# A change to a kernel

A Trainium2 kernel in raw Bass. Each change is traced through the code before it is run; then its result is given, and at the end why.

## The inputs

From the reference program:

~~~python
kernel_name = 'mk_adj_resnorm_d1_adj_r2_4d28b4'
_drawn_inputs = setup_inputs
def setup_inputs(seed: int=0):
    np.random.seed(seed)
    _w = jnp.asarray
    def _rec_inputs():
        import jax
        import jax.numpy as jnp
        _gk = jax.random.key(seed)
        x = -0.0002928 + 1 * jax.random.normal(jax.random.fold_in(_gk, 1), (8, 1024, 256), jnp.float32)
        _a = jax.random.bernoulli(jax.random.fold_in(_gk, 2), 0.0078125, (8, 1024, 1024))
        adj = _a
        return (x, adj)
    x, adj = _rec_inputs()
    def _L0_gnn_setup():
        import jax, jax.numpy as jnp
        import numpy as np
        QUERY_DIM = 256
        HEADS = 4
        DIM_HEAD = 64
        INNER = HEADS * DIM_HEAD
        B, N = (4, 1024)
        key = jax.random.key(seed)
        ks = jax.random.split(key, 6)
        s = 1.0 / np.sqrt(QUERY_DIM)
        x = jax.random.normal(ks[0], (B, N, QUERY_DIM), dtype=jnp.float32)
        adjacency_mask = jax.random.randint(ks[1], (B, N, N), 0, 2) > 0
        Wq = jax.random.normal(ks[2], (QUERY_DIM, INNER), dtype=jnp.float32) * s
        Wk = jax.random.normal(ks[3], (QUERY_DIM, INNER), dtype=jnp.float32) * s
        Wv = jax.random.normal(ks[4], (QUERY_DIM, INNER), dtype=jnp.float32) * s
        Wo = jax.random.normal(ks[5], (INNER, QUERY_DIM), dtype=jnp.float32) * (1.0 / np.sqrt(INNER))
        bo = jnp.zeros((QUERY_DIM,), dtype=jnp.float32)
        return {'x': x, 'adjacency_mask': adjacency_mask, 'Wq': Wq, 'Wk': Wk, 'Wv': Wv, 'Wo': Wo, 'bo': bo}
    _L0_gnn_all = _L0_gnn_setup()
    _L0_gnn_in = {k: v for k, v in _L0_gnn_all.items() if k in ('Wq', 'Wk', 'Wv', 'Wo', 'bo')}
    del _L0_gnn_all
    return {'x': x, 'adj': adj, 'L0_gnn_Wq': _L0_gnn_in['Wq'], 'L0_gnn_Wk': _L0_gnn_in['Wk'], 'L0_gnn_Wv': _L0_gnn_in['Wv'], 'L0_gnn_Wo': _L0_gnn_in['Wo'], 'L0_gnn_bo': _L0_gnn_in['bo']}
def setup_inputs(seed=0):
    import zlib
    import numpy as np
    out = dict(_drawn_inputs(seed))
    spreads = {'L0_gnn_bo': (0.0, 0.1)}
    factors = {}
    for name, (base, spread) in spreads.items():
        noise = np.random.default_rng([zlib.crc32(name.encode()), seed]).standard_normal(out[name].shape)
        drawn = base * np.exp(spread * noise) if base else spread * noise
        out[name] = jnp.asarray(drawn.astype(out[name].dtype))
    for name, factor in factors.items():
        out[name] = (out[name] * factor).astype(out[name].dtype)
    return out
~~~

## The kernel

This version passes the check below. Parts that the changes do not touch are left out, as marked.

~~~python
from contextlib import ExitStack
import concourse.bass as bass
from concourse import mybir
F32 = mybir.dt.float32
F32R = mybir.dt.float32r
BF16 = mybir.dt.bfloat16
U8 = mybir.dt.uint8
ALU = mybir.AluOpType
ACT = mybir.ActivationFunctionType
AX_X = mybir.AxisListType.X
P = 128
HALF = 512
COLUMNS = (slice(0, 64), slice(64, 128))
BIG = 2.0 ** 80
BATCHES = 8
EPS = 1e-5
def phase_order(pp, first=False, last=False):
    end = last and pp == 1
    extra = {
        0: {1: [("prj", 1), ("prj", 2)], 2: [("split", 0)], 3: [("v", 2), ("v", 3)], 5: [("o", 0), ("prj", 3)], 6: [("conv", 0)],
            7: [("o", 1), ("prj_early", 0), ("split", 1)]},
        1: {0: [("conv", 1)], 1: [("prj", 1), ("prj", 2)], 2: [("dev", 0)], 3: [("o", 2), ("o", 3)], 4: [("conv", 2)],
            5: [("prj", 3), ("prj_early", 0), ("dev", 1), ("scale", 0)], 6: [("scale", 2), ("conv", 3)],
            7: [("v", 0), ("v", 1), ("scale", 4), ("scale", 6)]},
    }[pp]
    after = {0: {6: [("st", 0)]}, 1: {0: [("st", 1)], 1: [("agg", 0)], 4: [("st", 2), ("st", 3)], 5: [("agg", 1)]}}[pp]
    if first:
        extra = {0: [("conv", 3)], 1: [("prj", 0), ("prj", 1), ("prj", 2), ("split_w", 0)], 3: [("v", 3)], 5: [("prj", 3), ("split", 0)],
                 6: [("conv", 0)], 7: [("prj_early", 0), ("split", 1)]}
        after = {}
    if end:
        extra = {1: [("o", 2), ("o", 3)], 2: [("dev", 0)], 3: [("dev", 1)], 4: [("scale", 0), ("scale", 2)], 5: [("scale", 4), ("scale", 6)]}
        after = {0: [("st", 1)], 1: [("agg", 0)], 2: [("st", 2), ("st", 3), ("agg", 1)]}
    blocks = []
    for n in range(8):
        order = [("mt", 0), ("max", (-1, 0)), ("max", (-1, 1))] if first and n == 0 else []
        if n == 0:
            attention = [("att_before", 6), ("att_before", 7)]
        elif end and n > 4:
            attention = [("att", n - 1)]
        else:
            attention = [("att", n - 2), ("att", n - 1)] if n % 2 == 0 else []
        if end and n == 7:
            order += [("s", (n, 0)), ("s", (n, 1)), ("norm_own", 0)] + attention
        else:
            order += [("max", (n, 0)), ("s", (n, 0)), ("s", (n, 1)), ("max", (n, 1))]
            if n % 4 == 1:
                order.append(("norm", n // 4))
            order += attention
        if n % 4 == 0:
            order.append(("raw", 0 if n else 1))
        order += after.get(n, [])
        if n % 4 == row_sums_at(end):
            order.append(("l", 0 if n > 4 else 1))
        items = extra.get(n, [])
        if n % 4 == 3 and not (end and n == 7):
            place = len([kind for kind, _ in items if kind == "o"])
            items = items[:place] + [("mt", n // 4 + 1)] + items[place:]
        order += items
        blocks.append(order)
    return blocks
def row_sums_at(end):
    return 1 if end else 2
ORDERS = [phase_order(0), phase_order(1)]
FIRST_ORDER = phase_order(0, first=True)
LAST_ORDERS = [phase_order(0, last=True), phase_order(1, last=True)]
def blocks_of(b, pp):
    if b == pp == 0:
        return FIRST_ORDER
    return (LAST_ORDERS if b == BATCHES - 1 else ORDERS)[pp]
def steps_of(b, pp):
    return [step for block in blocks_of(b, pp) for step in block]
PROLOGUE = [("prj", 0), ("prj", 1), ("max", (3, 0)), ("keep", 0), ("keep", 1), ("conv", 1), ("max", (4, 0)), ("prj", 2), ("keep", 2), ("max", (5, 0)),
            ("max", (6, 0)), ("prj", 3), ("keep", 3), ("max", (3, 1)), ("max", (4, 1)), ("conv", 2), ("v", 0), ("max", (5, 1)),
            ("v", 1), ("max", (6, 1)), ("v", 2)]
FIRST_MAXIMA = [(n - 3, a) for kind, (n, a) in [step for step in PROLOGUE if step[0] == "max"]]
UNITS = ((0, 0), (1, 0), (1, 1), (0, 1))
BANKS_OF = {"s": 2, "max": 2, "prj": 1, "prj_early": 1, "mt": 1, "v": 1, "o": 1, "l": 1, "norm": 1, "norm_own": 1}
class BankRing:
    def __init__(self, banks):
        self.banks, self.n, self.held = banks, 0, [None] * len(banks)
    def skip(self, kind):
        self.n += BANKS_OF.get(kind, 0)
    def take(self, kind, idx, b, pp):
        got = []
        for part in range(BANKS_OF[kind]):
            k = self.n % len(self.banks)
            got.append((self.banks[k], self.held[k]))
            self.held[k] = (kind, (*idx, part) if BANKS_OF[kind] == 2 else idx, b, pp)
            self.n += 1
        return got
def masked_attention_residual_norm(nc, xt, x, adj, adjt, wq, wk, wv, wo, bo, out):
    B, N, D = x.shape
    H = 4
    DH = D // H
    PAIRS = H // 2
    T = N // P
    KT = D // P
    SCALE = DH ** -0.5
    RING = 4
    WARM = 9
    assert B == BATCHES and T == 8 and KT == 2 and DH == 64 and PAIRS == 2 and N == 2 * HALF
    xt_v = xt.rearrange("b (k p) n -> b p k n", p=P)
    x_v = x.rearrange("b (t p) d -> b p t d", p=P)
    out_v = out.rearrange("b (t p) d -> b p t d", p=P)
    adj_v = adj.rearrange("b (c t p) n -> b c p t n", p=P, t=2)
    adjt_v = adjt.rearrange("b (c t p) n -> b c p t n", p=P, t=2)
    w_v = [w.rearrange("(k p) n -> p k n", p=P) for w in (wq, wk, wv, wo)]
    with ExitStack() as ctx:
        def sb(name, shape, dt=F32):
            return ctx.enter_context(nc.sbuf_tensor(name, shape, dt))
        def psum(name, shape):
            return ctx.enter_context(nc.psum_tensor(name, shape, F32))
        def sem(name):
            return ctx.enter_context(nc.semaphore(name))
        w_sb = [sb(f"w{n}", [P, KT, D]) for n in ("q", "k", "v", "o")]
        bias_row = sb("bias_row", [P, D])
        ident = sb("ident", [P, P])
        ones = sb("ones", [P, DH])
        eps = sb("eps", [P, 1])
        two = sb("two", [P, 1])
        sel = sb("sel", [P, P], F32R)
        sel_col = sb("sel_col", [P, 1])
        sel_t = sb("sel_t", [P, T // 2])
        place = sb("place", [P, T // 2])
        place_t = sb("place_t", [P, T // 2, 2])
        mrow = sb("mrow", [P, 2, HALF], F32R)
        xt_sb = sb("xt_sb", [P, KT, N])
        x_parts = [sb(f"x_{part}", [P, KT, N], F32R) for part in ("hi", "lo")]
        w_parts = [[sb(f"w{n}_{part}", [P, KT, D], F32R) for part in ("hi", "lo")] for n in ("q", "k", "v")]
        adj_u8 = [sb(f"adj_u8_{i}", [P, 2, N], U8) for i in range(3)]
        mask_n = sb("mask_n", [P, T, N], BF16)
        mask_t = sb("mask_t", [P, T, N], U8)
        staged = [sb(f"staged{i}", [P, 4, N], F32R) for i in range(2)]
        hi = [[t[:, 0], t[:, 2]] for t in staged]
        lo = [[t[:, 1], t[:, 3]] for t in staged]
        plain = sb("plain", [P, 2, N])
        v_sb = sb("v_sb", [P, T, D])
        probs = [sb(f"probs{i}", [P, 2, 2, HALF]) for i in range(RING)]
        psums = sb("psums", [P, 2, 2, HALF])
        raw = sb("raw", [P, 2, HALF])
        ot = sb("ot", [P, PAIRS, N])
        sums = sb("sums", [P, N])
        rsum = sb("rsum", [P, N])
        y = sb("y", [P, T, D])
        mx = sb("mx", [P, T, 2, 2])
        m = sb("m", [P, P])
        stats = sb("stats", [P, T, 6])
        mv = sb("mv", [P, T, 2])
        near = sb("near", [P, T])
        var = sb("var", [P, T])
        newton_t = sb("newton_t", [P, T])
        rstd = sb("rstd", [P, T])
        shift = sb("shift", [P, T])
        all_banks = [psum(f"ps{i}", [P, HALF]) for i in range(7)]
        ot_ps = psum("ot_ps", [P, HALF])
        names = ("wq_in wk_in wv_in wo_in bias_in xt_first wq2_in wk2_in xt0_in xt1_in adj_in0 adj_in1 adj_in2 mask0_in mask1_in mask2_in mask3_in x0_in x1_in out0_st out1_st w_pool "
                 "ident_set const_set sel_set st_full pv_done ot_out max_full mt_full prj_full prj_out v_full l_full o_full "
                 "masked max_red m_done mrow_done lo_done n_done half_done l_copied r_near newton weighed y_sum y_stat y_aggr "
                 "pair_done xh_done xl_done wh_done wl_done y_rstd y_tail tail_done y_done p_ready hi_done v_ready conv near_done sum_done xb_done")
        S = {n: sem(n) for n in names.split()}
        w_in = [S["wq_in"], S["wk_in"], S["wv_in"], S["wo_in"]]
        xt_in = [S["xt0_in"], S["xt1_in"]]
        adj_in = [S[f"adj_in{i}"] for i in range(3)]
        mask_in = [S[f"mask{c}_in"] for c in range(4)]
        x_in, out_st = [S["x0_in"], S["x1_in"]], [S["out0_st"], S["out1_st"]]
        def n_unit(s, n, a, h):
            return s * 32 + (4 * n + 2 * a + h + 1)
        def n_tile(s, n):
            return s * T + (n + 1)
        def n_max(s, i, a, h):
            if s == 0 and i < T // 2:
                return 2 * FIRST_MAXIMA.index((i, a)) + h + 1
            return s * 32 + (4 * i + 2 * a + h + 1)
        def n_half(s, f):
            return s * 2 + (f + 1)
        def n_sum(s, n):
            return s * 14 + (n // 4) * 7 + (n % 4) * 2 + 1
        def n_prj(s, k):
            return s * 4 + (k + 1)
        def n_four(b, c):
            return b * 4 + (c + 1)
        def max_of(s, n):
            return s + (n + 5) // T, (n + 5) % T
        def block_before(s, n):
            return (s, n - RING) if n >= RING else (s - 1, n - RING + T)
        def bank_free(kind, idx, b, pp):
            s = b * 2 + pp
            if kind == "s":
                return S["p_ready"], n_unit(s, *idx)
            if kind == "max":
                n, a, h = idx
                return S["max_red"], n_max(*max_of(s, n), a, h)
            if kind == "mt":
                return S["mrow_done"], n_half(s, idx)
            if kind == "prj":
                return S["prj_out"], n_prj(s + 1, idx)
            if kind == "prj_early":
                return S["prj_out"], n_prj(s + 2, idx)
            if kind == "v":
                return S["v_ready"], n_four(b + 1 if pp else b, idx)
            if kind == "l":
                return S["l_copied"], n_half(s - idx, idx)
            if kind == "norm":
                return S["n_done"], n_half(s - 1, idx)
            if kind == "norm_own":
                return S["n_done"], n_half(s, idx)
            return S["y_sum"], n_four(b - 1, idx)
        def present(kind, idx, pp, first, last):
            if kind == "prj":
                return not last or pp == 0
            if kind == "prj_early":
                return not last
            if kind == "mt":
                return not (last and pp == 1 and idx == 2)
            if kind == "max":
                return not (last and pp == 1 and idx[0] >= 3)
            if kind == "v":
                return not (last and pp == 1)
            if kind in ("att_before", "norm") or kind in ("l", "raw") and idx == 1:
                return not (first and pp == 0)
            if kind == "split":
                return not last
            if kind in ("o", "st", "agg", "dev", "scale"):
                return not first
            return True
        def drive(body):
            for b in range(B):
                body(b, b % 2, b == 0, b == B - 1)
        block = ctx.enter_context(nc.Block())
        @block.sync
        def _(sp):
            def load_adj(b, c):
                n = n_four(b, c) - 1
                if n >= 3:
                    sp.wait_ge(S["conv"], n - 2)
                sp.dma_start(adj_u8[n % 3][:], adj_v[b, c]).then_inc(adj_in[n % 3], 16)
            def load_mask(b, c):
                if b > 0:
                    sp.wait_ge(S["masked"], n_unit(b * 2 - 1, 4 + c, 1, 1))
                sp.dma_start(mask_t[:, 2 * c:2 * c + 2], adjt_v[b, c]).then_inc(mask_in[c], 16)
            def load_xt(b, f):
                if b == 1:
                    sp.wait_ge(S["prj_full"], n_prj(1, 2 * f + 1))
                    sp.wait_ge(S["v_full"], n_four(0, 2 * f + 1))
                elif b > 1:
                    sp.wait_ge(S["xl_done"], n_half(b - 2, f))
                fs = slice(f * HALF, (f + 1) * HALF)
                sp.dma_start(xt_sb[:, :, fs], xt_v[b][:, :, fs]).then_inc(xt_in[f], 16)
            def store(b, f):
                sp.wait_ge(S["y_done"], b * T + (T // 2) * (f + 1))
                h = slice(f * T // 2, (f + 1) * T // 2)
                sp.dma_start(out_v[b][:, h], y[:, h]).then_inc(out_st[f], 16)
            def load_x(b, f):
                if b > 0:
                    store(b - 1, f)
                    sp.wait_ge(out_st[f], b * 16)
                h = slice(f * T // 2, (f + 1) * T // 2)
                sp.dma_start(y[:, h], x_v[b][:, h]).then_inc(x_in[f], 16)
            def body(b, par, first, last):
                if first:
                    load_xt(1, 1)
                if not last:
                    for c in range(1 if first else 0, 3):
                        load_adj(b + 1, c)
                if b + 2 < B:
# ... lines 267 to 298 left out
            for c in range(4):
                if c < 2:
                    sp.wait_ge(S["y_done"], (B - 1) * T + 2 * c + 2)
                else:
                    sp.wait_ge(S["tail_done"], 2 * c - 2)
                h = slice(2 * c, 2 * c + 2)
# ... lines 305 to 308 left out
        def _(pe):
            ring = BankRing(all_banks)
            def take(kind, idx, b, pp):
                banks = []
                for bank, before in ring.take(kind, idx, b, pp):
                    if before is not None:
                        pe.wait_ge(*bank_free(*before))
                    banks.append(bank)
                return banks
# ... lines 318 to 332 left out
            def attend_tile(s, n, a):
                pp, j, f = s % 2, 2 * (n % 4) + a, n // 4
                if j == 0 and s + f > 0:
                    pe.wait_ge(S["ot_out"], n_half(s, f) - 1)
                if a == 0 and pp == 0 and f == 0:
                    pe.wait_ge(S["v_ready"], n_four(s // 2, n))
                pe.wait_ge(S["p_ready"], n_unit(s, n, a, 1))
                for h in range(2):
                    c = (pp * 2 + h) * DH
                    last = nc.tensor.matmul(ot_ps[h * DH:(h + 1) * DH], v_sb[:, j, c:c + DH], probs[n % RING][:, h, a],
                                            start=(j == 0), stop=(j == T - 1))
                return last
            def attend(s, n):
                attend_tile(s, n, 0)
                attend_tile(s, n, 1).then_inc(S["pv_done"], 1)
            def maxima(s, i, a, banks):
                r = s % 2
                if i == 0:
                    pe.wait_ge(S["hi_done"], n_prj(s, 1 + a))
                if i == T // 2:
                    pe.wait_ge(S["hi_done"], n_prj(s, 3))
                for h in range(2):
                    own = slice(h * DH, (h + 1) * DH)
                    nc.tensor.matmul(banks[h][:], hi[r][0][own, i * P:(i + 1) * P], hi[r][1][own, a * HALF:(a + 1) * HALF],
                                     start=True, stop=True).then_inc(S["max_full"], 1)
            def rows(s, f, bank):
                pe.wait_ge(S["m_done"], n_half(s, f) * 2)
                nc.tensor.matmul(bank[:, 0:P], m[:], ident[:], start=True, stop=True).then_inc(S["mt_full"], 1)
            def first_project(pp, k, bank, late=None):
                which, f = UNITS[k]
                for kt in range(KT):
                    if kt and late is not None:
                        pe.wait_ge(late, 16)
                    for half in COLUMNS:
                        last = nc.tensor.matmul(bank[half], w_sb[which][:, kt, pp * P + half.start:pp * P + half.stop],
                                                xt_sb[:, kt, f * HALF:(f + 1) * HALF], start=(kt == 0), stop=(kt == KT - 1))
                last.then_inc(S["prj_full"], 1)
# ... lines 370 to 382 left out
            def values(c, bank):
                xh, xl = x_parts
                wh, wl = w_parts[2]
                terms = ((xh, wh), (xh, wl), (xl, wh))
                for t in range(2):
                    j = 2 * c + t
                    for n, (tokens, weights) in enumerate(terms):
                        for kt in range(KT):
                            last = nc.tensor.matmul(bank[:, t * D:(t + 1) * D], tokens[:, kt, j * P:(j + 1) * P], weights[:, kt, :],
                                                    start=(n == kt == 0), stop=(n == 2 and kt == KT - 1))
                last.then_inc(S["v_full"], 1)
            def first_values(c, bank):
                for t in range(2):
                    j = 2 * c + t
                    for kt in range(KT):
                        for half in COLUMNS:
                            last = nc.tensor.matmul(bank[half, t * D:(t + 1) * D], xt_sb[:, kt, j * P + half.start:j * P + half.stop],
                                                    w_sb[2][:, kt, :], start=(kt == 0), stop=(kt == KT - 1))
                last.then_inc(S["v_full"], 1)
            def row_sums(s, f, bank):
                pe.wait_ge(S["sum_done"], n_sum(s, 4 * f + 3))
                for h in range(2):
                    last = nc.tensor.matmul(bank[h * DH:(h + 1) * DH, :], ones[:], psums[:, h, f], start=True, stop=True)
                last.then_inc(S["l_full"], 1)
            def output(c, bank):
                for t in range(2):
                    i = 2 * c + t
                    for kt in range(KT):
                        for half in COLUMNS:
                            last = nc.tensor.matmul(bank[half, t * D:(t + 1) * D], ot[:, kt, i * P + half.start:i * P + half.stop],
                                                    w_sb[3][:, kt, :], start=(kt == 0), stop=(kt == KT - 1))
                last.then_inc(S["o_full"], 1)
            def body(b, par, first, last):
                for pp in range(2):
                    s = b * 2 + pp
                    for kind, idx in steps_of(b, pp):
# ... lines 419 to 433 left out
                        if kind == "s":
                            scores(s, *idx, banks)
                        elif kind == "max":
                            maxima(*max_of(s, idx[0]), idx[1], banks)
                        elif kind == "mt":
# ... lines 439 to 460 left out
            for kind, idx in PROLOGUE:
# ... lines 462 to 464 left out
                if kind == "prj":
                    if idx == 1:
                        pe.wait_ge(S["wk_in"], 16)
                    if idx == 2:
                        pe.wait_ge(xt_in[1], 16)
                    first_project(0, idx, banks[0], xt_in[0] if idx == 0 else None)
                elif kind == "v":
                    if idx == 0:
                        pe.wait_ge(S["wv_in"], 16)
                    first_values(idx, banks[0])
                else:
                    maxima(0, idx[0] - 3, idx[1], banks)
            pe.wait_ge(S["wo_in"], 16)
# ... lines 478 to 480 left out
            drive(body)
            end = 2 * B - 1
            sums_at = [take("l", 1, B, 0)[0][:, 0:HALF // 2] for _ in range(2)]
            def add_sums(part, start=False, stop=False):
                for c in range(2):
                    for h in range(2):
                        last = nc.tensor.matmul(sums_at[c][h * DH:(h + 1) * DH], ones[:], part[:, h, c * HALF // 2:(c + 1) * HALF // 2],
                                                start=start, stop=stop)
                    if stop:
                        last.then_inc(S["l_full"], 1)
            attend_tile(end, T - 1, 0)
            add_sums(probs[(T - 1) % RING][:, :, 0], start=True)
            pe.wait_ge(S["p_ready"], n_unit(end, T - 1, 1, 1))
            add_sums(probs[(T - 1) % RING][:, :, 1])
            bank, = take("o", 0, B, 0)
            pe.wait_ge(S["n_done"], n_half(end, 0))
            output(0, bank)
            pe.wait_ge(S["sum_done"], n_sum(end, 5))
            add_sums(psums[:, :, 1])
            pe.wait_ge(S["pair_done"], 1)
            add_sums(psums[:, :, 0], stop=True)
            attend_tile(end, T - 1, 1).then_inc(S["pv_done"], 1)
            for c in range(1, 4):
                bank, = take("o", c, B, 0)
# ... lines 505 to 508 left out
        def _(dve):
            ring = BankRing(all_banks)
            def mask(s, n, a, banks):
                j, f = 2 * (n % 4) + a, n // 4
                if s % 2 == 0 and f == 0 and a == 0:
                    dve.wait_ge(mask_in[n], 16 * (s // 2 + 1))
                for h in range(2):
                    dve.wait_ge(S["st_full"], n_unit(s, n, a, h))
                    nc.vector.scalar_tensor_tensor(out=banks[h][:], in0=mask_t[:, j, f * HALF:(f + 1) * HALF], scalar=-1.0, in1=banks[h][:],
                                                   op0=ALU.add, op1=ALU.add).then_inc(S["masked"], 1)
            def sum_pair():
                both = probs[6 % RING]
                dve.wait_ge(S["l_full"], n_half(2 * B - 1, 0))
                nc.vector.tensor_tensor(out=psums[:, :, 0], in0=both[:, :, 0], in1=both[:, :, 1], op=ALU.add).then_inc(S["pair_done"], 1)
            def maxima(s, i, a, banks):
# ... lines 524 to 526 left out
                for h in range(2):
                    dve.wait_ge(S["max_full"], n_max(s, i, a, h))
                    nc.vector.tensor_tensor_reduce(
                        out=banks[h][:], in0=banks[h][:], in1=mask_n[:, i, a * HALF:(a + 1) * HALF], scale=1.0,
                        scalar=-3.0e38, op0=ALU.add, op1=ALU.max, accum_out=mx[:, i, h, a:a + 1]).then_inc(S["max_red"], 1)
                if i % 4 == 3 and a == 1:
                    f = i // 4
# ... lines 534 to 536 left out
                    for at in (0, DH):
                        nc.vector.tensor_reduce(m[:, at:at + T], mx[:, 4 * f:4 * f + 4], AX_X, ALU.max).then_inc(S["m_done"], 1)
            def rows(s, f, bank):
                dve.wait_ge(S["mt_full"], n_half(s, f))
                rows = slice(0, DH + T)
                nc.vector.tensor_tensor(out=mrow[rows, f % 2].rearrange("p (t q) -> p t q", q=P),
                                        in0=bank[rows, 0:P].rearrange("p (a q) -> p a q", a=1).to_broadcast([DH + T, T // 2, P]),
                                        in1=place[rows].to_broadcast([DH + T, T // 2, P]),
                                        op=ALU.mult).then_inc(S["mrow_done"], 1)
            def normalise(s, f, bank):
                if s >= 2:
                    dve.wait_ge(S["o_full"], n_four(s // 2 - 1, 2 * f + 1))
                dve.wait_ge(S["weighed"], n_half(s, f))
                dve.wait_ge(S["newton"], n_half(s, f) * 2)
                nc.vector.tensor_tensor(out=ot[:, s % 2, f * HALF:(f + 1) * HALF], in0=bank[:], in1=raw[:, f], op=ALU.mult).then_inc(S["n_done"], 1)
            def residual(b, c, bank):
                dve.wait_ge(S["xb_done"], b * 2 + c // 2 + 1)
                dve.wait_ge(S["o_full"], n_four(b, c))
                ys = y[:, 2 * c:2 * c + 2, :]
                nc.vector.tensor_tensor(out=ys, in0=bank[:].rearrange("p (t d) -> p t d", t=2), in1=ys,
                                        op=ALU.add).then_inc(S["y_sum"], 1)
            def statistics(b, c):
                dve.wait_ge(S["y_sum"], n_four(b, c))
                for t in range(2 * c, 2 * c + 2):
                    nc.vector.bn_stats(stats[:, t, :], y[:, t, :]).then_inc(S["y_stat"], 1)
            def aggregate(b, tiles):
                dve.wait_ge(S["y_stat"], b * T + tiles.stop)
                for t in range(T)[tiles]:
                    nc.vector.bn_aggr(mv[:, t, :], stats[:, t, :]).then_inc(S["y_aggr"], 1)
            def finish(tiles, count):
                def link(n):
                    dve.wait_ge(S["y_tail"], count * 4 + n)
                v, r, t = var[:, tiles], near[:, tiles], newton_t[:, tiles]
                nc.vector.tensor_scalar(v, mv[:, tiles, 1], EPS, None, ALU.add).then_inc(S["y_tail"], 1)
                dve.wait_ge(S["near_done"], 4 * B + 2 * count)
                nc.vector.tensor_tensor(out=t, in0=r, in1=r, op=ALU.mult).then_inc(S["y_tail"], 1)
                link(2)
                nc.vector.scalar_tensor_tensor(out=t, in0=t, scalar=-0.5, in1=v, op0=ALU.mult, op1=ALU.mult).then_inc(S["y_tail"], 1)
                link(3)
                nc.vector.scalar_tensor_tensor(out=rstd[:, tiles], in0=t, scalar=1.5, in1=r, op0=ALU.add, op1=ALU.mult).then_inc(S["y_tail"], 1)
                link(4)
            def scale(tiles):
                for t in range(T)[tiles]:
                    nc.vector.tensor_scalar(y[:, t, :], y[:, t, :], mv[:, t, 0:1], rstd[:, t:t + 1],
                                            ALU.subtract, ALU.mult).then_inc(S["tail_done"], 1)
            def body(b, par, first, last):
                for pp in range(2):
                    s = b * 2 + pp
                    for kind, idx in steps_of(b, pp):
                        if not present(kind, idx, pp, first, last):
                            ring.skip(kind)
                            continue
                        banks = [bank for bank, _ in ring.take(kind, idx, b, pp)] if kind in BANKS_OF else []
                        if kind == "s":
                            mask(s, *idx, banks)
                        elif kind == "max":
                            maxima(*max_of(s, idx[0]), idx[1], banks)
                        elif kind == "mt":
# ... lines 595 to 612 left out
            nc.vector.tensor_reduce(sel_col[:], sel_t[:], AX_X, ALU.add).then_inc(S["sel_set"], 1)
            nc.vector.tensor_reduce(place[:], place_t[:], AX_X, ALU.add).then_inc(S["sel_set"], 1)
            dve.wait_ge(S["sel_set"], 4)
            nc.vector.tensor_copy(sel[:], sel_col[:].to_broadcast([P, P])).then_inc(S["sel_set"], 1)
            nc.vector.tensor_scalar(place[:], place[:], -1.0, None, ALU.mult).then_inc(S["sel_set"], 1)
            dve.wait_ge(S["sel_set"], 6)
            for kind, idx in PROLOGUE:
                if kind not in BANKS_OF:
                    continue
                banks = [bank for bank, _ in ring.take(kind, idx, -1, 1)]
                if kind == "max":
                    maxima(0, idx[0] - 3, idx[1], banks)
            drive(body)
# ... lines 626 to 641 left out
            for c in range(1, 4):
                if c > 1:
                    residual(B - 1, c, out_banks[c])
                statistics(B - 1, c)
                aggregate(B - 1, slice(0, 4) if c == 1 else slice(2 * c, 2 * c + 2))
            for c in range(2):
                tiles = slice(T // 2 + 2 * c, T // 2 + 2 * c + 2)
# ... lines 649 to 651 left out
        def _(act):
            ring = BankRing(all_banks)
            def convert(b, c):
                n = n_four(b, c) - 1
                act.wait_ge(adj_in[n % 3], 16 * (n // 3 + 1))
                if b > 0:
                    act.wait_ge(S["max_red"], n_max(b * 2 - 1, 2 * c + 1, 1, 1))
                nc.scalar.activation(mask_n[:, 2 * c:2 * c + 2, :], adj_u8[n % 3][:], ACT.Copy, bias=-1.0, scale=1.0).then_inc(S["conv"], 1)
            def exp(s, n, a, banks):
                if a == 0 and s * T + n >= RING:
                    before = block_before(s, n)
                    act.wait_ge(S["pv_done"], n_tile(*before))
                    act.wait_ge(S["sum_done"], n_sum(*before))
                for h in range(2):
                    act.wait_ge(S["masked"], n_unit(s, n, a, h))
                    nc.scalar.activation(probs[n % RING][:, h, a], banks[h][:], ACT.Exp, scale=SCALE * BIG).then_inc(S["p_ready"], 1)
            def split_tokens(b, f):
                fs = slice(f * HALF, (f + 1) * HALF)
                act.wait_ge(xt_in[f], 16 * b + 16)
                if b > 1:
                    act.wait_ge(S["prj_full"], n_prj(b * 2 - 1, 2 * f + 1))
                    act.wait_ge(S["v_full"], n_four(b - 1, 2 * f + 1))
                nc.scalar.copy(x_parts[0][:, :, fs], xt_sb[:, :, fs]).then_inc(S["xh_done"], 1)
            def split_weights():
                for n, late in enumerate(("wq2_in", "wk2_in", "wv_in")):
                    act.wait_ge(S[late], 16)
                    nc.scalar.copy(w_parts[n][0][:], w_sb[n][:]).then_inc(S["wh_done"], 1)
            def complement(count, queries, place):
                act.wait_ge(S["newton"], count * 2 - 1)
                nc.scalar.activation(place, sums[:, queries], ACT.Identity, bias=two[:, 0:1], scale=-1.0).then_inc(S["newton"], 1)
            def near_reciprocal(count, queries):
                nc.scalar.activation(rsum[:, queries], sums[:, queries], ACT.Ln).then_inc(S["r_near"], 1)
                act.wait_ge(S["r_near"], count * 2 - 1)
                nc.scalar.activation(rsum[:, queries], rsum[:, queries], ACT.Exp, scale=-1.0).then_inc(S["r_near"], 1)
            def high_part(s, k, bank):
                which, f = UNITS[k]
                act.wait_ge(S["prj_full"], n_prj(s, k))
                nc.scalar.activation(hi[s % 2][which][:, f * HALF:(f + 1) * HALF], bank[:], ACT.Copy,
                                     scale=1.0 if which else 1.0 / BIG).then_inc(S["hi_done"], 1)
            def rounded_part(s, k):
                which, f = UNITS[k]
                fs = slice(f * HALF, (f + 1) * HALF)
                act.wait_ge(S["prj_out"], n_prj(s, k))
                nc.scalar.copy(hi[s % 2][which][:, fs], plain[:, which, fs]).then_inc(S["hi_done"], 1)
            def whole_part(s, k, bank):
                which, f = UNITS[k]
                act.wait_ge(S["prj_full"], n_prj(s, k))
                if s > 0:
                    act.wait_ge(S["lo_done"], n_prj(s - 1, k))
                nc.scalar.activation(plain[:, which, f * HALF:(f + 1) * HALF], bank[:], ACT.Copy,
                                     scale=1.0 if which else 1.0 / BIG).then_inc(S["prj_out"], 1)
            def values(b, c, bank):
                act.wait_ge(S["v_full"], n_four(b, c))
                if b > 0:
                    act.wait_ge(S["pv_done"], n_tile(b * 2 - 1, 4 + c))
                nc.scalar.copy(v_sb[:, 2 * c:2 * c + 2, :], bank[:].rearrange("p (t d) -> p t d", t=2)).then_inc(S["v_ready"], 1)
            def attention(s, f):
                act.wait_ge(S["pv_done"], n_tile(s, 4 * f + 3))
                if s > 0:
                    act.wait_ge(S["n_done"], n_half(s - 1, f))
                nc.scalar.copy(raw[:, f], ot_ps[:]).then_inc(S["ot_out"], 1)
            def row_sums(s, f, bank):
                fs = slice(f * HALF, (f + 1) * HALF)
                act.wait_ge(S["l_full"], n_half(s, f))
                if s > 0:
                    act.wait_ge(S["n_done"], n_half(s - 1, f))
                nc.scalar.copy(sums[:, fs], bank[:]).then_inc(S["l_copied"], 1)
                act.wait_ge(S["l_copied"], n_half(s, f))
                near_reciprocal(n_half(s, f), fs)
            def deviation(b, tiles, count):
                act.wait_ge(S["y_aggr"], b * T + tiles.stop)
                nc.scalar.activation(near[:, tiles], mv[:, tiles, 1], ACT.Ln, bias=eps[:, 0:1], scale=1.0).then_inc(S["near_done"], 1)
                act.wait_ge(S["near_done"], count * 2 - 1)
                nc.scalar.activation(near[:, tiles], near[:, tiles], ACT.Exp, scale=-0.5).then_inc(S["near_done"], 1)
            def scale(b, tiles):
                if tiles.start % 4 == 0:
                    act.wait_ge(S["y_rstd"], n_half(b, tiles.start // 4) * 7)
                for t in range(T)[tiles]:
                    nc.scalar.activation(y[:, t, :], y[:, t, :], ACT.Identity, bias=shift[:, t:t + 1],
                                         scale=rstd[:, t:t + 1]).then_inc(S["y_done"], 1)
            def body(b, par, first, last):
                for pp in range(2):
                    s = b * 2 + pp
                    for kind, idx in steps_of(b, pp):
# ... lines 736 to 741 left out
                        if not present(kind, idx, pp, first, last):
                            ring.skip(kind)
                            continue
                        taken = ring.take(kind, idx, b, pp) if kind in BANKS_OF else []
                        banks = [bank for bank, _ in taken]
                        if kind == "split_w":
# ... lines 748 to 750 left out
                        elif kind in ("norm", "norm_own"):
                            act.wait_ge(*bank_free(*taken[0][1]))
                            complement(n_half(s - 1 if kind == "norm" else s, idx), slice(idx * HALF, (idx + 1) * HALF), banks[0][:])
                        elif kind == "s":
                            exp(s, *idx, banks)
                        elif kind == "raw":
                            attention(s - idx, idx)
                        elif kind in ("prj", "prj_early"):
                            target = s + 1 if kind == "prj" else s + 2
                            whole_part(target, idx, banks[0])
                            rounded_part(target, idx)
# ... lines 762 to 803 left out
        def _(pool):
# ... lines 805 to 813 left out
            def ratio(count, queries):
                l, r = sums[:, queries], rsum[:, queries]
                pool.wait_ge(S["r_near"], count * 2)
                nc.gpsimd.tensor_tensor(out=l, in0=l, in1=r, op=ALU.mult).then_inc(S["newton"], 1)
            def weigh(s, f):
                pool.wait_ge(S["ot_out"], n_half(s, f))
                nc.gpsimd.tensor_tensor(out=raw[:, f], in0=raw[:, f], in1=rsum[:, f * HALF:(f + 1) * HALF], op=ALU.mult).then_inc(S["weighed"], 1)
            def exact(count, queries):
                l, r = sums[:, queries], rsum[:, queries]
                pool.wait_ge(S["newton"], count * 2)
                nc.gpsimd.tensor_tensor(out=r, in0=r, in1=l, op=ALU.mult).then_inc(S["weighed"], 1)
            def low_tokens(b, f):
                fs = slice(f * HALF, (f + 1) * HALF)
                pool.wait_ge(S["xh_done"], n_half(b - 1, f))
                nc.gpsimd.tensor_tensor(out=x_parts[1][:, :, fs], in0=xt_sb[:, :, fs], in1=x_parts[0][:, :, fs].bitcast(F32),
                                        op=ALU.subtract).then_inc(S["xl_done"], 1)
            def low_weights():
                for n in range(3):
                    pool.wait_ge(S["wh_done"], n + 1)
                    nc.gpsimd.tensor_tensor(out=w_parts[n][1][:], in0=w_sb[n][:], in1=w_parts[n][0][:].bitcast(F32),
                                            op=ALU.subtract).then_inc(S["wl_done"], 1)
            def low_part(s, k):
                (which, f) = UNITS[k]
                fs = slice(f * HALF, (f + 1) * HALF)
                pool.wait_ge(S["hi_done"], n_prj(s, k))
                pool.wait_ge(S["prj_out"], n_prj(s, k))
                nc.gpsimd.tensor_tensor(out=lo[s % 2][which][:, fs], in0=plain[:, which, fs], in1=hi[s % 2][which][:, fs].bitcast(F32),
                                        op=ALU.subtract).then_inc(S["lo_done"], 1)
            def sum_tile(s, n, a):
                f, both = n // 4, probs[n % RING]
                pool.wait_ge(S["p_ready"], n_unit(s, n, a, 1))
                if n % 4 == 0:
                    if a == 0:
                        return
                    if s > 0:
                        pool.wait_ge(S["l_full"], n_half(s - 1, f))
                    nc.gpsimd.tensor_tensor(out=psums[:, :, f], in0=both[:, :, 0], in1=both[:, :, 1], op=ALU.add).then_inc(S["sum_done"], 1)
                    return
                pool.wait_ge(S["sum_done"], n_sum(s, n - 1) + a)
                nc.gpsimd.tensor_tensor(out=psums[:, :, f], in0=psums[:, :, f], in1=both[:, :, a], op=ALU.add).then_inc(S["sum_done"], 1)
            def add_bias(b, f):
                h = slice(f * T // 2, (f + 1) * T // 2)
                pool.wait_ge([S["x0_in"], S["x1_in"]][f], b * 16 + 16)
                nc.gpsimd.tensor_tensor(out=y[:, h], in0=y[:, h], in1=bias_row[:].rearrange("p (a d) -> p a d", a=1).to_broadcast([P, T // 2, D]),
                                        op=ALU.add).then_inc(S["xb_done"], 1)
            def deviation(b, f):
                h, count = slice(f * T // 2, (f + 1) * T // 2), n_half(b, f)
                def link(n):
                    pool.wait_ge(S["y_rstd"], (count - 1) * 7 + n)
# ... lines 863 to 875 left out
            def body(b, par, first, last):
                for pp in range(2):
                    s = b * 2 + pp
                    for n, block in enumerate(blocks_of(b, pp)):
                        if (pp, n) == (1, 3 if last else 4) and not first:
                            deviation(b - 1, 0)
                        if (pp, n) == (1, 4 if last else 6) and not first:
                            deviation(b - 1, 1)
                        summed = not (last and pp == 1 and n > 5)
                        f = 0 if n > 4 else 1
                        queries = slice(f * HALF, (f + 1) * HALF)
                        if summed:
                            sum_tile(s, n, 0)
                        if n % 4 == row_sums_at(last and pp == 1) and s - f >= 0:
                            ratio(n_half(s - f, f), queries)
                        if summed:
                            sum_tile(s, n, 1)
                        for kind, idx in block:
# ... lines 894 to 901 left out
                            elif kind == "split_w":
                                low_weights()
                        if n % 4 == row_sums_at(last and pp == 1) + 1 and s - f >= 0:
                            weigh(s - f, f)
                        if (pp, n) == (0, 3) and not first:
                            add_bias(b - 1, 1)
                        if (pp, n) == (1, 6 if last else 7):
                            add_bias(b, 0)
                if last:
# ... lines 911 to 920 left out
_OUT = ((8, 1024, 256), "float32")
def kernel(x, adj, L0_gnn_Wq, L0_gnn_Wk, L0_gnn_Wv, L0_gnn_Wo, L0_gnn_bo):
# ... lines 923 to 933 left out
    for name, a in sent.items():
        a = _np.ascontiguousarray(a)
        arrays[f"in_{name}_dram"] = a
        args.append(nc.dram_tensor(f"in_{name}_dram", a.shape, _mybir.dt.from_np(a.dtype), kind="ExternalInput").ap())
    args.append(nc.dram_tensor("out_0_dram", _OUT[0], _mybir.dt.from_np(_np.dtype(_OUT[1])), kind="ExternalOutput").ap())
# ... lines 939 to 942 left out
~~~

## The check

Each version is built for the chip and then run in the instruction-level simulator with its race detector on. The run must end, and the outputs must be finite and agree with the reference within bounds. A version can fail by a data race, a semaphore race, a deadlock, NaN or inf, wrong values, a read of memory that it has not written, or a refusal by the build. The simulator fills memory that was never written with NaN and refuses most reads of bytes that still belong to an earlier tile.

## Change 1, to the kernel above

~~~diff
--- before.py
+++ after.py
@@ -44,7 +44,7 @@
             order += [("s", (n, 0)), ("s", (n, 1)), ("norm_own", 0)] + attention
         else:
             order += [("max", (n, 0)), ("s", (n, 0)), ("s", (n, 1)), ("max", (n, 1))]
-            if n % 4 == 1:
+            if n % 4 == row_sums_at(end):
                 order.append(("norm", n // 4))
             order += attention
         if n % 4 == 0:
@@ -54,7 +54,7 @@
             order.append(("l", 0 if n > 4 else 1))
         items = extra.get(n, [])
         if n % 4 == 3 and not (end and n == 7):
-            place = len([kind for kind, _ in items if kind == "o"])
+            place = max(1, len([kind for kind, _ in items if kind == "o"])) if items else 0
             items = items[:place] + [("mt", n // 4 + 1)] + items[place:]
         order += items
         blocks.append(order)
~~~

### Trace

1. Hunk 1 moves `("norm", n // 4)` from blocks 1 and 5 to blocks 2 and 6 in phases other than the end phase. It touches the bank ring position, `newton`, `weighed`, `n_done`, `sums`, `rsum`, `raw`, `ot`. Hunk 2 moves `("mt", ...)` inside blocks 3 and 7: a ring bank, `mt_full`, `mrow_done`, `mrow`.

2. Lists under hunk 2. Phase 0, block 3: `v2, mt1, v3`, formerly `mt1, v2, v3`. Phase 1, block 7: `v0, mt2, v1, scale...`. First phase: block 3 `v3, mt1`, block 7 `prj_early0, mt2, split1`. End, block 3: `dev1, mt1`. Lists whose leading items are `o` give the same place as before. Every engine derives its ring from the same lists, and absent kinds are skipped, so bank numbers still agree across engines.

3. Is the norm bank free when ACT writes it in block 2? Eight bank takes precede norm: max(2,0), s(2,0), s(2,1), max(2,1), two each. Seven back is max(2,0) part 1. ACT executes `act.wait_ge(*bank_free(*taken[0][1]))`, thus `max_red` for that part, which DVE raises before it reaches normalise. Block 6 has the same pattern, so no cycle and no PSUM overlap arises here.

4. Does the later norm wait on later work? Norm 0 in phase s handles (s-1,0). Its ratio runs on Pool in block 6 and its weigh in block 7 of phase s-1. Norm 1 handles (s-1,1): ratio in block 2, weigh in block 3, norm in block 6. Example s=3: norm 0 awaits `newton` 9 on ACT, then 10 and `weighed` 5 on DVE; 9 and `weighed` 5 come from earlier blocks, 10 from ACT's complement in the same norm step.

5. Could `newton` be met by the wrong increment? With s=3, complement of count 5 should bring 10 and ratio of count 6 should bring 11. In block 2 the list still has norm before `l`. ACT issues complement, then the row-sum copy, waits `l_copied`, then raises `r_near`; Pool's ratio waits `r_near` 12. The Trainium skill's PSUM page calls the ScalarE queue strict FIFO, and the copy's completion is awaited behind the complement in that queue. Ratio 6 therefore follows complement 5. The next complement waits for 11. The order survives with less distance.

6. Buffer reuse by the late norm. `attention` for (s,0), block 4, waits `n_done` of (s-1,0), norm in block 2. Raw 1 at block 0 of phase s waits for (s-2,1), norm in block 6 of s-1. `row_sums` (s,0) at block 6 waits for (s-1,0); `l` 1 at block 2 handles (s-1,1) and waits for (s-2,1). Each wait points backwards, and it closes overwriting of `raw`, `sums` and `rsum`.

7. Does output see `ot` in time? Output 0 comes in phase 0 block 5, after norm 0 in block 2. Output 2 comes in phase 1 block 3, after norm 1 in phase 0 block 6. Conversely normalise waits `o_full`: (2b,0) at phase 1 block 2 needs output 1, issued in phase 0 block 7; (2b,1) at block 6 needs output 3, issued in block 3. No cycle. PE's own `n_done` wait for a mid-run output is in the left-out lines; that form is untouched.

8. The end phase keeps blocks 1 and 5, since `row_sums_at(True)` is 1. Its predecessor put norm 1 in block 6, still before the end phase starts. Ring totals per phase stay equal.

9. Moved mt: in phase 1 block 7 the seven-back holders are max(7,0) part 1 for v0, s(7,0) part 0 for mt, s(7,0) part 1 for v1. mt waits `p_ready` of a block 7 exp, which needs neither mt2 nor v. Rows needs `m_done`, raised by the DVE reduction after max(6,1) in block 6. The maxima it belongs to are i=3 of the next phase, as required.

10. Is `mrow` late or overwritten? mt1 still precedes block 4 and mt2 still precedes the next block 0. `mrow[rows, f % 2]` alternates halves; `mt_full` comes from PE behind the preceding scores. The consuming wait in `scores` is left out and unchanged.

11. Could v or prj_early, now ahead of mt, need mt? `first_values` reads `xt_sb` and `w_sb`; values reads `x_parts` and `w_parts`. ACT's v copy waits `v_full` and older `pv_done`: v0 needs tile 4, attended in block 6. First-phase prj_early0 depends on split 0 from block 5. At the end, dev1 depends on agg 1 in block 2. None reads `mrow` or `m`. Next-phase s(0,1) takes v0 and mt banks, waiting `v_ready` and `mrow_done`, both issued earlier.

12. No new operand appears. The riskiest point is complement 5 against ratio 6 on `newton`, closed by the `l_copied` and `r_near` waits behind the complement. The forecast is a pass, with left-out lines as residual risk.

Verdict before the run: it passes the check (chance of passing: 86 in 100).

### Result

The version passed the check. It also gave the right result on a Trainium2 chip.

## Why change 1 passed

A near version failed with a semaphore race:

~~~text
SemaphoreRace: DVE (I-9043) waits for semaphore $144 newton >= 58, which can be met by Pool (I-12759) (incremented it to 58) and also by Activation (I-11446) (incremented it to 59): on hardware the wait may pass after either.
~~~

From that version to this one:

~~~diff
--- before.py
+++ after.py
@@ -45,5 +45,5 @@
         else:
             order += [("max", (n, 0)), ("s", (n, 0)), ("s", (n, 1)), ("max", (n, 1))]
-            if n % 4 == 2:
+            if n % 4 == row_sums_at(end):
                 order.append(("norm", n // 4))
             order += attention
~~~

The decisive rule, read from the code, is that `complement` for one half must issue on ACT before the `row_sums` of the next half. Both `ratio` and `complement` increment `newton`. The two share block 2 or 6 in ordinary phases and block 1 or 5 in the end phase, where `row_sums_at(end)` is 1. In each case `norm` is appended before `l`.

For count 29, half (14,0), complement should raise `newton` from 57 to 58. ACT then copies the sums of count 30 and waits on `l_copied`. It raises `r_near` to 60, and only then can Pool's `ratio` raise `newton` to 59. The skill's strict FIFO for ScalarE supports the first link.

The near version used `n % 4 == 2` in the end phase too, while `l` stayed at block 1. ACT thus released ratio 30 before issuing complement 29. Both could then start from 57. The message shows this: Pool incremented to 58, Activation to 59, and DVE waited for 58 in what is likely `normalise(14, 0)`. DVE could read the bank before complement filled it. Using `row_sums_at(end)` in the norm condition moves the two together.

The trace in hindsight. The forecast was right. Step 5 decided it, with the `newton` order of complement and ratio; step 8 added that the end phase keeps norm in blocks 1 and 5. Step 5 worked only an ordinary phase, s=3, and step 8 did not spell out that `norm` also precedes `l` inside end block 1, which is the near version's failing place. Steps 7 and 10 noted left-out waits in the PE body and `scores`; the passing run leaves no simulator fault there, and the chip run gave the right result.

To carry over. When a step is moved within a phase schedule and two engines increment one counting semaphore, check the order of the two increments in every phase variant, the end phase included, and within a shared block as well as between blocks.
